# Halo rows of the synthesis step moved on chip by ScalarE copies instead of DMAs, with a re-laid edge matrix and a reordered group schedule

A Trainium2 kernel in raw Bass, reviewed for correctness before it was run.

## The reference

~~~python
import numpy as np
import jax
import jax.numpy as jnp
def _softmax(x, axis=-1):
    return jax.nn.softmax(x, axis=axis)
def _gelu(x):
    return jax.nn.gelu(x, approximate=True)
def _silu(x):
    return jax.nn.silu(x)
def _sigmoid(x):
    return jax.nn.sigmoid(x)
def _layernorm(x, axis=-1, eps=1e-5):
    m = jnp.mean(x, axis=axis, keepdims=True)
    v = jnp.var(x, axis=axis, keepdims=True)
    return (x - m) / jnp.sqrt(v + eps)
def _scatter_add(tgt, idx, src, axis=0):
    return tgt.at[idx].add(src)
def _segment_sum(src, seg, n):
    return jax.ops.segment_sum(src, seg, n)
kernel_name = 'mk_conv_seq_d1_conv_nhwc64_3f3014'
def setup_inputs(seed: int = 0):
    np.random.seed(seed)
    _w = jnp.asarray
    def _rec_inputs():
        import jax
        import jax.numpy as jnp
        _gk = jax.random.key(seed)
        x = -8.161e-05 + 0.9999 * jax.random.normal(jax.random.fold_in(_gk, 1), (8, 512, 207, 64), jnp.float32)
        return x
    x = _rec_inputs()
    def _L0_conv_setup():
        import jax, jax.numpy as jnp
        import numpy as np
        from jax import lax
        _DEC_LO = np.array([-0.010597401784997278, 0.032883011666982945, 0.030841381835986965, -0.18703481171888114, -0.02798376941698385, 0.6308807679295904, 0.7148465705525415, 0.23037781330885523], dtype=np.float32)
        _DEC_HI = np.array([-0.23037781330885523, 0.7148465705525415, -0.6308807679295904, -0.02798376941698385, 0.18703481171888114, 0.030841381835986965, -0.032883011666982945, -0.010597401784997278], dtype=np.float32)
        _L = 8
        _LEVEL = 3
        _ANA_K = jnp.asarray(np.stack([_DEC_LO[::-1].copy(), _DEC_HI[::-1].copy()]))[:, None, :]
        _SYN_K = jnp.asarray(np.stack([_DEC_LO, _DEC_HI]))[None, :, :]
        def _dwt(sig):
            out = lax.conv_general_dilated(sig[:, None, :], _ANA_K, (2,), [(_L - 2, _L - 1)], dimension_numbers=('NCH', 'OIH', 'NCH'))
            return (out[:, 0], out[:, 1])
        def _idwt(ca, cd):
            lhs = jnp.stack([ca, cd], axis=1)
            out = lax.conv_general_dilated(lhs, _SYN_K, (1,), [(1, 1)], lhs_dilation=(2,), dimension_numbers=('NCH', 'OIH', 'NCH'))
            return out[:, 0]
        key = jax.random.key(seed)
        ks = jax.random.split(key, 4)
        B, T, N, D = (8, 512, 207, 64)
        x = jax.random.normal(ks[0], (B, T, N, D), dtype=jnp.float32)
        component_weights = jax.random.normal(ks[1], (_LEVEL + 1, 1, 1, D, 1), dtype=jnp.float32) * 0.2
        proj_w = jax.random.normal(ks[2], (D, D), dtype=jnp.float32) * (1.0 / np.sqrt(D).astype(np.float32))
        proj_b = jax.random.normal(ks[3], (D,), dtype=jnp.float32) * 0.01
        return {'x': x, 'component_weights': component_weights, 'proj_w': proj_w, 'proj_b': proj_b}
    _L0_conv_all = _L0_conv_setup()
    _L0_conv_in = {k: v for k, v in _L0_conv_all.items() if k in ('component_weights', 'proj_w', 'proj_b', )}
    del _L0_conv_all
    return {
        "x": x,
        "L0_conv_component_weights": _L0_conv_in["component_weights"],
        "L0_conv_proj_w": _L0_conv_in["proj_w"],
        "L0_conv_proj_b": _L0_conv_in["proj_b"],
    }
def reference(x, L0_conv_component_weights, L0_conv_proj_w, L0_conv_proj_b):
    import jax
    import jax.numpy as jnp
    def _L0_conv_ref(x, component_weights, proj_w, proj_b):
        import jax, jax.numpy as jnp
        import numpy as np
        from jax import lax
        _DEC_LO = np.array([-0.010597401784997278, 0.032883011666982945, 0.030841381835986965, -0.18703481171888114, -0.02798376941698385, 0.6308807679295904, 0.7148465705525415, 0.23037781330885523], dtype=np.float32)
        _DEC_HI = np.array([-0.23037781330885523, 0.7148465705525415, -0.6308807679295904, -0.02798376941698385, 0.18703481171888114, 0.030841381835986965, -0.032883011666982945, -0.010597401784997278], dtype=np.float32)
        _L = 8
        _LEVEL = 3
        _ANA_K = jnp.asarray(np.stack([_DEC_LO[::-1].copy(), _DEC_HI[::-1].copy()]))[:, None, :]
        _SYN_K = jnp.asarray(np.stack([_DEC_LO, _DEC_HI]))[None, :, :]
        def _dwt(sig):
            out = lax.conv_general_dilated(sig[:, None, :], _ANA_K, (2,), [(_L - 2, _L - 1)], dimension_numbers=('NCH', 'OIH', 'NCH'))
            return (out[:, 0], out[:, 1])
        def _idwt(ca, cd):
            lhs = jnp.stack([ca, cd], axis=1)
            out = lax.conv_general_dilated(lhs, _SYN_K, (1,), [(1, 1)], lhs_dilation=(2,), dimension_numbers=('NCH', 'OIH', 'NCH'))
            return out[:, 0]
        B, T, N, D = x.shape
        sig = x.transpose(0, 2, 3, 1).reshape(-1, T)
        a = sig
        details = []
        for _ in range(_LEVEL):
            a, d = _dwt(a)
            details.append(d)
        coeffs = [a] + details[::-1]
        w = component_weights.reshape(_LEVEL + 1, D)
        enh = []
        for i, c in enumerate(coeffs):
            m = c.shape[-1]
            enh.append((c.reshape(-1, D, m) * w[i][None, :, None]).reshape(-1, m))
        rec = enh[0]
        for d in enh[1:]:
            rec = _idwt(rec[:, :d.shape[-1]], d)
        Tr = rec.shape[-1]
        if Tr > T:
            rec = rec[:, :T]
        elif Tr < T:
            rec = jnp.pad(rec, ((0, 0), (0, T - Tr)))
        xr = rec.reshape(B, N, D, T).transpose(0, 3, 1, 2)
        return x + xr @ proj_w.T + proj_b
    def _gn(v, G=32, eps=1e-5):
        B_, H_, W_, C_ = v.shape
        g = v.reshape(B_, H_, W_, G, C_ // G)
        m = jnp.mean(g, axis=(1, 2, 4), keepdims=True)
        s = jnp.var(g, axis=(1, 2, 4), keepdims=True)
        return ((g - m) / jnp.sqrt(s + eps)).reshape(v.shape)
    def _ln_c(v, eps=1e-6):
        m = jnp.mean(v, axis=-1, keepdims=True)
        s = jnp.var(v, axis=-1, keepdims=True)
        return (v - m) / jnp.sqrt(s + eps)
    def _ln_t(v, eps=1e-5):
        m = jnp.mean(v, axis=-1, keepdims=True)
        s = jnp.var(v, axis=-1, keepdims=True)
        return (v - m) / jnp.sqrt(s + eps)
    def _to_tokens(v):
        B_, H_, W_, C_ = v.shape
        return v.reshape(B_, H_ * W_, C_)
    def _from_tokens(t, like):
        return t.reshape(like.shape)
    x = _L0_conv_ref(x, L0_conv_component_weights, L0_conv_proj_w, L0_conv_proj_b)
    return x
_drawn_inputs = setup_inputs
def setup_inputs(seed=0):
    import zlib
    import numpy as np
    out = dict(_drawn_inputs(seed))
    spreads = {}
    factors = {'L0_conv_proj_b': 4.73}
    for name, (base, spread) in spreads.items():
        noise = np.random.default_rng([zlib.crc32(name.encode()), seed]).standard_normal(out[name].shape)
        drawn = base * np.exp(spread * noise) if base else spread * noise
        out[name] = jnp.asarray(drawn.astype(out[name].dtype))
    for name, factor in factors.items():
        out[name] = (out[name] * factor).astype(out[name].dtype)
    return out
~~~

## The kernel before

This version passed the check below.

~~~python
import concourse.bass as bass
from concourse import mybir
from contextlib import ExitStack
import itertools
import numpy as np
BATCH, TIME, NODES, CHANNELS = 8, 512, 207, 64
LEVELS = 3
COMPONENTS = LEVELS + 1
PERIOD = 2 ** LEVELS
WINDOW = 128
WINDOWS = TIME // WINDOW
HALF = WINDOW // 2
STEP = HALF // PERIOD
CORE = [STEP, STEP, 2 * STEP, 4 * STEP]
HALO = [6, 6, 5, 3]
HALO_COLS = sum(HALO)
HALF_COLS = HALF + HALO_COLS
QUAD = 32
PART_WINDOWS = 2
PARTS = WINDOWS // PART_WINDOWS
PART_COLS = PART_WINDOWS * WINDOW + HALO_COLS
SEAM = PART_WINDOWS * WINDOW
TAIL_AT = PART_COLS + SEAM
PAIR_COLS = TAIL_AT + QUAD
PAIR = 2 * CHANNELS
PAIRS = 4
GROUP = PAIRS * PAIR
NODE_COLS = GROUP // 2
ORDER = [2, 3, 0, 1]
PLACE = [ORDER.index(w) for w in range(WINDOWS)]
UNITS = [(2, 3), (0, 1)]
LATE, EARLY = 0, 1
EDGE_PARTS = 3
BIAS_AT = EDGE_PARTS * HALO_COLS
BIAS_PARTS = 3
SLOTS = 4
SLOT_NODES = 18
SLOT_PAIRS = SLOT_NODES // 2
SLOT = SLOT_NODES * CHANNELS
SLOTS_ALL = BATCH * NODES // SLOT_NODES
TURNS = SLOTS_ALL // SLOTS
GROUPS = SLOTS * SLOT_PAIRS // PAIRS
COEF_SETS = 3
DEC_LO = np.array([-0.010597401784997278, 0.032883011666982945, 0.030841381835986965, -0.18703481171888114,
                   -0.02798376941698385, 0.6308807679295904, 0.7148465705525415, 0.23037781330885523], np.float32)
DEC_HI = np.array([-0.23037781330885523, 0.7148465705525415, -0.6308807679295904, -0.02798376941698385,
                   0.18703481171888114, 0.030841381835986965, -0.032883011666982945, -0.010597401784997278],
                  np.float32)
def level_matrices(n):
    taps = len(DEC_LO)
    m = (n + 2 * taps - 3 - taps) // 2 + 1
    ana = np.zeros((2, m, n))
    syn = np.zeros((2, n, m))
    for f, h in enumerate((DEC_LO, DEC_HI)):
        for k in range(m):
            for j in range(taps):
                t = 2 * k + j - (taps - 2)
                if 0 <= t < n:
                    ana[f, k, t] = h[taps - 1 - j]
        for t in range(n):
            for j in range(taps):
                q = t + j - 1
                if q >= 0 and q % 2 == 0 and q // 2 < m:
                    syn[f, t, q // 2] = h[j]
    return ana, syn
def half_columns(half):
    cols = []
    for i in range(COMPONENTS):
        cols += [(i, half * CORE[i] + k) for k in range(HALO[i])]
    for i in range(COMPONENTS):
        cols += [(i, half * CORE[i] + k) for k in range(HALO[i], CORE[i])]
    for i in range(COMPONENTS):
        cols += [(i, (half + 1) * CORE[i] + k) for k in range(HALO[i])]
    return cols
def constant_matrices():
    n, to_parent, from_parent = TIME, np.eye(TIME), np.eye(TIME)
    analysis, synthesis = [], []
    for _ in range(LEVELS):
        ana, syn = level_matrices(n)
        analysis.insert(0, ana[1] @ to_parent)
        synthesis.insert(0, from_parent @ syn[1])
        to_parent, from_parent = ana[0] @ to_parent, from_parent @ syn[0]
        n = ana.shape[1]
    analysis.insert(0, to_parent)
    synthesis.insert(0, from_parent)
    half = 2
    t0 = half * HALF
    a = np.zeros((HALF, HALF_COLS), np.float32)
    for c, (i, k) in enumerate(half_columns(half)):
        a[:, c] = analysis[i][k, t0:t0 + HALF]
    own = half_columns(half)[0:HALF] + half_columns(half + 1)[0:HALF]
    s = np.stack([synthesis[i][t0:t0 + WINDOW, k] for i, k in own]).astype(np.float32)
    e = np.stack([synthesis[i][t0:t0 + WINDOW, k] for i, k in half_columns(half + 1)[HALF:]]).astype(np.float32)
    edge = np.zeros((HALF, WINDOW), np.float32)
    edge[0:BIAS_AT] = np.concatenate([e] * EDGE_PARTS)
    edge[BIAS_AT:BIAS_AT + BIAS_PARTS] = 1.0
    return np.concatenate([a, a]), s, np.concatenate([edge, edge])
def component_runs():
    cols = []
    for half in range(2 * PART_WINDOWS):
        cols += [i for i, _ in half_columns(half)[0:HALF]]
    cols += [i for i, _ in half_columns(0)[HALF:]]
    first = 0
    for i, run in itertools.groupby(cols):
        n = len(list(run))
        yield first, n, i
        first += n
def wavelet_mix(nc, x, comp_w, w_t, bias, analysis_m, synthesis_m, edge_m, out):
    fp32 = mybir.dt.float32
    fp32r = mybir.dt.float32r
    ALU = mybir.AluOpType
    ACT = mybir.ActivationFunctionType
    ENG = mybir.EngineType
    def by_window(ap):
        return ap.rearrange("b (w p) n d -> b p w (n d)", p=WINDOW)
    x_view, out_view = by_window(x), by_window(out)
    with ExitStack() as ctx:
        def sb(name, shape, dtype=fp32):
            return ctx.enter_context(nc.sbuf_tensor(name, shape, dtype))
        def pb(name, shape):
            return ctx.enter_context(nc.psum_tensor(name, shape, fp32))
        def sem(name):
            return ctx.enter_context(nc.semaphore(name))
        x_sb = sb("x_sb", [WINDOW, WINDOWS, SLOTS * SLOT])
        analysis_sb = sb("analysis_sb", [WINDOW, HALF_COLS])
        synthesis_sb = sb("synthesis_sb", [WINDOW, WINDOW])
        synthesis_hi = sb("synthesis_hi", [WINDOW, WINDOW], fp32r)
        synthesis_lo = sb("synthesis_lo", [WINDOW, WINDOW], fp32r)
        edge_sb = sb("edge_sb", [2 * HALF, WINDOW])
        edge_w = sb("edge_w", [2 * HALF, WINDOW], fp32r)
        edge_lo = sb("edge_lo", [2 * HALF, WINDOW], fp32r)
        w_sb = sb("w_sb", [PAIR, PAIR])
        comp_sb = sb("comp_sb", [PAIR, COMPONENTS])
        scale_sb = sb("scale_sb", [PAIR, PARTS, PART_COLS])
        bias_sb = sb("bias_sb", [1, GROUP])
        bias_rest = sb("bias_rest", [1, GROUP])
        bias_parts = sb("bias_parts", [1, BIAS_PARTS, GROUP], fp32r)
        coefs_sb = sb("coefs_sb", [PAIR, COEF_SETS * PAIRS, PAIR_COLS])
        proj_hi = [sb(f"proj_hi{w}", [WINDOW, GROUP], fp32r) for w in range(WINDOWS)]
        proj_lo = [sb(f"proj_lo{w}", [WINDOW, GROUP], fp32r) for w in range(WINDOWS)]
        tail_sb = sb("tail_sb", [4 * QUAD, PAIRS * QUAD])
        tail_hi = sb("tail_hi", [4 * QUAD, PAIRS * QUAD], fp32r)
        tail_lo = sb("tail_lo", [4 * QUAD, PAIRS * QUAD], fp32r)
        stack_sb = [sb(f"stack_sb{u}", [2 * HALF, GROUP], fp32r) for u in range(2)]
        coefs_ps = pb("coefs_ps", [PAIR, PARTS, 512])
        proj_ps = [pb(f"proj_ps{i}", [WINDOW, 2, 512]) for i in range(2)]
        synth_ps = [pb(f"synth_ps{i}", [WINDOW, GROUP]) for i in range(2)]
        cleared = sem("cleared")
        analysis_loaded = sem("analysis_loaded")
        comp_loaded = sem("comp_loaded")
        w_loaded = sem("w_loaded")
        bias_loaded = sem("bias_loaded")
        consts_loaded = sem("consts_loaded")
        scale_built = sem("scale_built")
        hi_built = sem("hi_built")
        lo_built = sem("lo_built")
        bias_split = sem("bias_split")
        rest_built = sem("rest_built")
        stacks_set = sem("stacks_set")
        first_loaded = [sem(f"first_loaded{i}") for i in range(3)]
        loaded = [sem(f"loaded{s}") for s in range(SLOTS)]
        stored = [sem(f"stored{s}") for s in range(SLOTS)]
        half_analysed = sem("half_analysed")
        analysed = sem("analysed")
        scaled = sem("scaled")
        seamed = sem("seamed")
        projected = sem("projected")
        hi_copied = sem("hi_copied")
        lo_copied = sem("lo_copied")
        turned = sem("turned")
        tail_hi_copied = sem("tail_hi_copied")
        tail_lo_copied = sem("tail_lo_copied")
        edge_moved = {w: sem(f"edge_moved{w}") for w in (1, 2, 3)}
        tail_moved = [sem(f"tail_moved{part}") for part in range(EDGE_PARTS)]
        half_synthesised = sem("half_synthesised")
        synthesised = sem("synthesised")
        summed = sem("summed")
        SLOT_DMAS = 2
        FIRST_NODES = [0, 4, 10, SLOT_NODES]
        EDGE_DMAS = EDGE_PARTS
        TAIL_DMAS = 4
        STACK_DMAS = 2 + 4 * BIAS_PARTS
        half_rows = [slice(0, HALF), slice(HALF, 2 * HALF)]
        node_rows = [slice(0, CHANNELS), slice(CHANNELS, 2 * CHANNELS)]
        def coefs_of(g, p):
            return coefs_sb[:, (g % COEF_SETS) * PAIRS + p, :]
        def own_cols(w):
            at = (w // PART_WINDOWS) * PART_COLS + (w % PART_WINDOWS) * WINDOW
            return slice(at, at + WINDOW)
        def proj_of(w):
            return proj_ps[PLACE[w] % 2]
        block = ctx.enter_context(nc.Block())
        @block.sync
        def _(sp):
            def slot_views(k, view, first=0, last=SLOT_NODES):
                s = k % SLOTS
                node = k * SLOT_NODES + first
                end = k * SLOT_NODES + last
                parts = []
                while node < end:
                    b, n = node // NODES, node % NODES
                    count = min(end - node, NODES - n)
                    at = s * SLOT + (node - k * SLOT_NODES) * CHANNELS
                    parts.append((view[b, :, :, n * CHANNELS:(n + count) * CHANNELS],
                                  x_sb[:, :, at:at + count * CHANNELS]))
                    node += count
                return parts
            def halves(parts):
                if len(parts) == SLOT_DMAS:
                    return parts
                (dram, slot), = parts
                return [(dram[:, 0:2, :], slot[:, 0:2, :]), (dram[:, 2:4, :], slot[:, 2:4, :])]
            def load_slot(k):
                for dram, slot in halves(slot_views(k, x_view)):
                    sp.dma_start(slot, dram).then_inc(loaded[k % SLOTS], 16)
            def store_slot(k):
                for dram, slot in halves(slot_views(k, out_view)):
                    sp.dma_start(dram, slot).then_inc(stored[k % SLOTS], 16)
            for i in range(3):
                (dram, slot), = slot_views(0, x_view, FIRST_NODES[i], FIRST_NODES[i + 1])
                sp.dma_start(slot, dram).then_inc(first_loaded[i], 16)
            sp.wait_ge(consts_loaded, 16 * 2)
            for k in range(1, SLOTS - 1):
                load_slot(k)
            for k in range(SLOTS_ALL):
                turn, s = k // SLOTS, k % SLOTS
                groups = turn * GROUPS + -(-(s + 1) * SLOT_PAIRS // PAIRS)
                sp.wait_ge(summed, groups * WINDOWS)
                store_slot(k)
                ahead = k + SLOTS - 1
                if ahead < SLOTS_ALL:
                    if k > 0:
                        before = k - 1
                        sp.wait_ge(stored[before % SLOTS], (before // SLOTS + 1) * 16 * SLOT_DMAS)
                    load_slot(ahead)
            for s in range(SLOTS):
                sp.wait_ge(stored[s], TURNS * 16 * SLOT_DMAS)
        @block.gpsimd
        def _(pool):
            pool.wait_ge(comp_loaded, 2 * 16)
            for part in range(PARTS):
                for c, n, i in component_runs():
                    last = nc.gpsimd.tensor_copy(scale_sb[:, part, c:c + n],
                                                 comp_sb[:, i:i + 1].to_broadcast([PAIR, n]))
            last.then_inc(scale_built, 1)
            def add_seam(turn, g, p):
                done = (turn * GROUPS + g) * PAIRS + p
                coefs = coefs_of(g, p)
                halo, own = coefs[:, SEAM:SEAM + HALO_COLS], coefs[:, PART_COLS:PART_COLS + HALO_COLS]
                pool.wait_ge(scaled, done + 1)
                nc.gpsimd.tensor_tensor(own, halo, own, ALU.add).then_inc(seamed, 1)
            def split_tail(turn, g):
                pool.wait_ge(tail_hi_copied, turn * GROUPS + g + 1)
                nc.gpsimd.tensor_tensor(tail_lo[:, :], tail_sb[:, :], tail_hi[:, :].bitcast(fp32),
                                        ALU.subtract).then_inc(tail_lo_copied, 1)
            def turn_of(turn, last=False):
                for g in range(GROUPS):
                    def seam_ahead(p):
                        if g + 1 < GROUPS:
                            add_seam(turn, g + 1, p)
                        elif not last:
                            add_seam(turn + 1, 0, p)
                    seam_ahead(0)
                    seam_ahead(1)
                    split_tail(turn, g)
                    seam_ahead(2)
                    seam_ahead(3)
            for p in range(PAIRS):
                add_seam(0, 0, p)
            turn_of(0)
            with nc.Fori(1, TURNS - 1, engines=(ENG.Pool,), hint_back_edge=True) as turn:
                turn_of(turn)
            turn_of(TURNS - 1, last=True)
        @block.tensor
        def _(pe):
            pe.wait_ge(analysis_loaded, 16)
            def analyse_half(w, side, start, stop):
                at = (w % PART_WINDOWS) * WINDOW + side * HALF
                return lambda cols: nc.tensor.matmul(coefs_ps[:, w // PART_WINDOWS, at:at + HALF_COLS],
                                                     x_sb[half_rows[side], w, cols], analysis_sb[half_rows[side], :],
                                                     start=start, stop=stop, skip_group_check=True)
            def pair_cols(g, p):
                local = g * PAIRS + p
                return slice(local * PAIR, (local + 1) * PAIR)
            def analyse_first(turn, g, p, first):
                local = g * PAIRS + p
                slot = local // SLOT_PAIRS
                if first and slot == 0:
                    for i in range(3):
                        if 2 * local == FIRST_NODES[i]:
                            pe.wait_ge(first_loaded[i], 16)
                elif local % SLOT_PAIRS == 0:
                    before = 0 if slot == 0 else 16 * SLOT_DMAS
                    pe.wait_ge(loaded[slot], turn * (16 * SLOT_DMAS) + before)
                if not (first and local == 0):
                    pe.wait_ge(scaled, (turn * GROUPS + g) * PAIRS + p)
                cols = pair_cols(g, p)
                analyse_half(0, 0, True, False)(cols)
                analyse_half(2, 1, True, False)(cols)
                analyse_half(1, 0, False, False)(cols)
                analyse_half(3, 1, False, False)(cols).then_inc(half_analysed, 1)
            def analyse_second(turn, g, p):
                pe.wait_ge(half_analysed, (turn * GROUPS + g) * PAIRS + (p + 1))
                cols = pair_cols(g, p)
                analyse_half(2, 0, False, False)(cols)
                analyse_half(0, 1, False, False)(cols)
                analyse_half(3, 0, False, True)(cols)
                analyse_half(1, 1, False, True)(cols).then_inc(analysed, 1)
            def project(turn, g, w, pairs, first):
                group = turn * GROUPS + g
                if pairs[0] == 0:
                    if w in UNITS[LATE]:
                        if not (first and g == 0):
                            pe.wait_ge(lo_copied, group * WINDOWS + (PLACE[w] - 1))
                    else:
                        pe.wait_ge(lo_copied, group * WINDOWS + (PLACE[w] - 1))
                        if w == ORDER[3]:
                            pe.wait_ge(turned, group + 1)
                for p in pairs:
                    if w == ORDER[0]:
                        pe.wait_ge(seamed, group * PAIRS + (p + 1))
                    for node in range(2):
                        out_cols = proj_of(w)[:, node, 0:NODE_COLS].rearrange("k (h p c) -> k h p c", h=2, p=PAIRS)
                        rows = node_rows[node]
                        mm = nc.tensor.matmul(out_cols[:, :, p, :], coefs_of(g, p)[rows, own_cols(w)],
                                              w_sb[rows, rows].rearrange("k (h c) -> k h c", h=2),
                                              start=True, stop=True, skip_group_check=True)
                if pairs[-1] == PAIRS - 1 and w != ORDER[1]:
                    mm.then_inc(projected, 1)
            def project_tail(g):
                at = (g % COEF_SETS) * PAIRS
                for node in range(2):
                    rows = node_rows[node]
                    mm = nc.tensor.matmul(proj_of(ORDER[1])[:, node, NODE_COLS:NODE_COLS + PAIRS * QUAD], w_sb[rows, :],
                                          coefs_sb[rows, at:at + PAIRS, TAIL_AT:TAIL_AT + QUAD],
                                          start=True, stop=True, skip_group_check=True)
                mm.then_inc(projected, 1)
            def products(u):
                low, high = UNITS[u]
                return [(synthesis_lo, proj_hi[low], proj_hi[high]), (synthesis_hi, proj_lo[low], proj_lo[high]),
                        (synthesis_hi, proj_hi[low], proj_hi[high])]
            def synthesise_first(turn, g, u, steps, first):
                group = turn * GROUPS + g
                if steps[0] == 0:
                    pe.wait_ge(lo_copied, group * WINDOWS + (2 * u + 2))
                    if not (first and g == 0 and u == 0):
                        pe.wait_ge(summed, group * WINDOWS + 2 * u)
                for step in steps:
                    weight, low, high = products(u)[step]
                    nc.tensor.matmul(synth_ps[0][:, :], weight[half_rows[0], :], low[half_rows[0], :],
                                     start=step == 0, stop=False, skip_group_check=True)
                    mm = nc.tensor.matmul(synth_ps[1][:, :], weight[half_rows[1], :], high[half_rows[1], :],
                                          start=step == 0, stop=False, skip_group_check=True)
                if steps[-1] == 2:
                    mm.then_inc(half_synthesised, 1)
            def synthesise_second(turn, g, u):
                group = turn * GROUPS + g
                pe.wait_ge(half_synthesised, group * 2 + (u + 1))
                for weight, low, high in products(u):
                    nc.tensor.matmul(synth_ps[1][:, :], weight[half_rows[0], :], high[half_rows[0], :],
                                     start=False, stop=False, skip_group_check=True)
                    nc.tensor.matmul(synth_ps[0][:, :], weight[half_rows[1], :], low[half_rows[1], :],
                                     start=False, stop=False, skip_group_check=True)
                if u == LATE:
                    for part in range(EDGE_PARTS):
                        pe.wait_ge(tail_moved[part], (group + 1) * (16 * TAIL_DMAS))
                    pe.wait_ge(edge_moved[3], (group + 1) * (16 * EDGE_DMAS))
                else:
                    pe.wait_ge(edge_moved[2], (group + 1) * (16 * EDGE_DMAS))
                    pe.wait_ge(edge_moved[1], (group + 1) * (16 * EDGE_DMAS))
                nc.tensor.matmul(synth_ps[1][:, :], edge_w[half_rows[0], :], stack_sb[u][half_rows[0], :],
                                 start=False, stop=True, skip_group_check=True)
                nc.tensor.matmul(synth_ps[0][:, :], edge_w[half_rows[1], :], stack_sb[u][half_rows[1], :],
                                 start=False, stop=True, skip_group_check=True).then_inc(synthesised, 1)
            def turn_of(turn, first=False, last=False):
                for g in range(GROUPS):
                    start = first and g == 0
                    behind = (turn, g - 1) if g > 0 else (turn - 1, GROUPS - 1)
                    ahead = (turn, g + 1) if g + 1 < GROUPS else (turn + 1, 0)
                    early = first and g + 1 < GROUPS
                    def first_ahead(p):
                        if not (last and g + 1 == GROUPS):
                            analyse_first(*ahead, p, early)
                    def second_ahead(p):
                        if not (last and g + 1 == GROUPS):
                            analyse_second(*ahead, p)
                    if not start:
                        synthesise_second(*behind, LATE)
                    project(turn, g, 2, [0], first)
                    first_ahead(0)
                    project(turn, g, 2, [1, 2, 3], first)
                    second_ahead(0)
                    project(turn, g, 3, [0, 1, 2, 3], first)
                    project_tail(g)
                    first_ahead(1)
                    if not start:
                        synthesise_first(*behind, EARLY, [0, 1, 2], False)
                    second_ahead(1)
                    if not start:
                        synthesise_second(*behind, EARLY)
                    project(turn, g, 0, [0], first)
                    first_ahead(2)
                    project(turn, g, 0, [1, 2, 3], first)
                    second_ahead(2)
                    project(turn, g, 1, [0, 1, 2, 3], first)
                    if start:
                        pe.wait_ge(lo_built, 2)
                        pe.wait_ge(stacks_set, 16 * STACK_DMAS)
                    synthesise_first(turn, g, LATE, [0], first)
                    first_ahead(3)
                    synthesise_first(turn, g, LATE, [1, 2], first)
                    second_ahead(3)
            for p in range(PAIRS):
                analyse_first(0, 0, p, True)
                analyse_second(0, 0, p)
            pe.wait_ge(w_loaded, 2 * 16)
            turn_of(0, first=True)
            with nc.Fori(1, TURNS - 1, engines=(ENG.PE,), hint_back_edge=True) as turn:
                turn_of(turn)
            turn_of(TURNS - 1, last=True)
            synthesise_second(TURNS - 1, GROUPS - 1, LATE)
            synthesise_first(TURNS - 1, GROUPS - 1, EARLY, [0, 1, 2], False)
            synthesise_second(TURNS - 1, GROUPS - 1, EARLY)
        @block.scalar
        def _(act):
            act.dma_start(analysis_sb[:, :], analysis_m).then_inc(analysis_loaded, 16)
            for half in node_rows:
                act.dma_start(comp_sb[half, :], comp_w).then_inc(comp_loaded, 16)
            act.wait_ge(cleared, 1)
            for half in node_rows:
                act.dma_start(w_sb[half, half], w_t).then_inc(w_loaded, 16)
            act.dma_start(synthesis_sb[:, :], synthesis_m).then_inc(consts_loaded, 16)
            act.dma_start(edge_sb[:, :], edge_m).then_inc(consts_loaded, 16)
            act.dma_start(bias_sb[:, :], bias).then_inc(bias_loaded, 16)
            act.wait_ge(consts_loaded, 16 * 2)
            nc.scalar.activation(synthesis_hi[:, :], synthesis_sb[:, :], ACT.Copy).then_inc(hi_built, 1)
            nc.scalar.activation(edge_w[:, :], edge_sb[:, :], ACT.Copy).then_inc(hi_built, 1)
            act.wait_ge(bias_loaded, 16)
            nc.scalar.activation(bias_parts[:, 0, :], bias_sb[:, :], ACT.Copy).then_inc(bias_split, 1)
            act.wait_ge(rest_built, 1)
            nc.scalar.activation(bias_parts[:, 1, :], bias_rest[:, :], ACT.Copy).then_inc(bias_split, 1)
            act.wait_ge(lo_built, 2)
            for half in range(2):
                low = slice(half * HALF + 2 * HALO_COLS, half * HALF + 3 * HALO_COLS)
                act.dma_start(edge_w[low, :].bitcast(fp32), edge_lo[low, :].bitcast(fp32)).then_inc(stacks_set, 16)
            act.wait_ge(rest_built, 2)
            act.wait_ge(cleared, 2)
            for u in range(2):
                for half in range(2):
                    for part in range(BIAS_PARTS):
                        row = half * HALF + BIAS_AT + part
                        act.dma_start(stack_sb[u][row:row + 1, :].bitcast(fp32),
                                      bias_parts[:, part, :].bitcast(fp32)).then_inc(stacks_set, 16)
            def copy_high(turn, g, w, first):
                group = turn * GROUPS + g
                act.wait_ge(projected, group * WINDOWS + (PLACE[w] + 1))
                if not (first and g == 0):
                    act.wait_ge(synthesised, group * 2 + (-1 if w in UNITS[LATE] else 0))
                    if w in edge_moved:
                        act.wait_ge(edge_moved[w], group * (16 * EDGE_DMAS))
                nc.scalar.activation(proj_hi[w][:, :].rearrange("k (n c) -> k n c", n=2),
                                     proj_of(w)[:, :, 0:NODE_COLS], ACT.Copy).then_inc(hi_copied, 1)
            def copy_tail_high(turn, g, first):
                group = turn * GROUPS + g
                act.wait_ge(turned, group + 1)
                if not (first and g == 0):
                    for part in range(EDGE_PARTS):
                        act.wait_ge(tail_moved[part], group * (16 * TAIL_DMAS))
                nc.scalar.activation(tail_hi[:, :], tail_sb[:, :], ACT.Copy).then_inc(tail_hi_copied, 1)
            def move_edge(turn, g, w, u, half, first):
                group = turn * GROUPS + g
                act.wait_ge(lo_copied, group * WINDOWS + (PLACE[w] + 1))
                if not (first and g == 0):
                    act.wait_ge(synthesised, group * 2 + (u - 1))
                for part, source in enumerate((proj_hi[w], proj_lo[w], proj_hi[w])):
                    at = half * HALF + part * HALO_COLS
                    act.dma_start(stack_sb[u][at:at + HALO_COLS, :].bitcast(fp32),
                                  source[0:HALO_COLS, :].bitcast(fp32)).then_inc(edge_moved[w], 16)
            def move_tail(turn, g, first):
                group = turn * GROUPS + g
                act.wait_ge(tail_lo_copied, group + 1)
                if not (first and g == 0):
                    act.wait_ge(synthesised, group * 2 - 1)
                for part, source in enumerate((tail_hi, tail_lo, tail_hi)):
                    at = part * HALO_COLS
                    for q in range(4):
                        act.dma_start(
                            stack_sb[LATE][at:at + HALO_COLS, q * NODE_COLS // 2:(q + 1) * NODE_COLS // 2].bitcast(fp32),
                            source[q * QUAD:q * QUAD + HALO_COLS, :].bitcast(fp32)).then_inc(tail_moved[part], 16)
            def turn_of(turn, first=False):
                for g in range(GROUPS):
                    behind = (turn, g - 1) if g > 0 else (turn - 1, GROUPS - 1)
                    if not (first and g == 0):
                        move_edge(*behind, 1, EARLY, 1, first and g == 1)
                    copy_high(turn, g, 2, first)
                    copy_high(turn, g, 3, first)
                    move_edge(turn, g, 3, LATE, 1, first)
                    move_edge(turn, g, 2, EARLY, 0, first)
                    copy_tail_high(turn, g, first)
                    move_tail(turn, g, first)
                    copy_high(turn, g, 0, first)
                    copy_high(turn, g, 1, first)
            turn_of(0, first=True)
            with nc.Fori(1, TURNS, engines=(ENG.Activation,), hint_back_edge=True) as turn:
                turn_of(turn)
            move_edge(TURNS - 1, GROUPS - 1, 1, EARLY, 1, False)
        @block.vector
        def _(dve):
            nc.vector.memset(w_sb[:, :], 0.0).then_inc(cleared, 1)
            nc.vector.memset(coefs_sb[:, :, TAIL_AT + HALO_COLS:PAIR_COLS], 0.0)
            nc.vector.memset(stack_sb[0][:, :].bitcast(fp32), 0.0)
            nc.vector.memset(stack_sb[1][:, :].bitcast(fp32), 0.0).then_inc(cleared, 1)
            dve.wait_ge(scale_built, 1)
            def scale_pair(turn, g, p, first):
                group = turn * GROUPS + g
                dve.wait_ge(analysed, group * PAIRS + (p + 1))
                if p == 0 and not (first and g < COEF_SETS):
                    dve.wait_ge(projected, (group - COEF_SETS + 1) * WINDOWS)
                nc.vector.tensor_tensor(
                    coefs_of(g, p)[:, 0:PARTS * PART_COLS].rearrange("c (two k) -> c two k", two=PARTS),
                    coefs_ps[:, :, 0:PART_COLS], scale_sb[:, :, :], ALU.mult).then_inc(scaled, 1)
            def split_low(turn, g, w):
                dve.wait_ge(hi_copied, (turn * GROUPS + g) * WINDOWS + (PLACE[w] + 1))
                by_node = "k (n c) -> k n c"
                nc.vector.tensor_tensor(proj_lo[w][:, :].rearrange(by_node, n=2), proj_of(w)[:, :, 0:NODE_COLS],
                                        proj_hi[w][:, :].bitcast(fp32).rearrange(by_node, n=2),
                                        ALU.subtract).then_inc(lo_copied, 1)
            def turn_tail(turn, g, first):
                group = turn * GROUPS + g
                dve.wait_ge(projected, group * WINDOWS + 2)
                if not (first and g == 0):
                    dve.wait_ge(tail_lo_copied, group)
                for node in range(2):
                    rows = node_rows[node]
                    last = nc.vector.transpose(tail_sb[rows, :],
                                               proj_of(ORDER[1])[rows, node, NODE_COLS:NODE_COLS + PAIRS * QUAD])
                last.then_inc(turned, 1)
            def add_window(turn, g, w):
                group = turn * GROUPS + g
                dve.wait_ge(synthesised, group * 2 + (PLACE[w] // 2 + 1))
                cols = x_sb[:, w, g * GROUP:(g + 1) * GROUP].rearrange("t (p q c) -> t q p c", p=PAIRS, q=4)
                rec = synth_ps[PLACE[w] % 2][:, :].rearrange("t (q p c) -> t q p c", p=PAIRS, q=4)
                nc.vector.tensor_tensor(cols, rec, cols, ALU.add).then_inc(summed, 1)
            def turn_of(turn, first=False, last=False):
                for g in range(GROUPS):
                    behind = (turn, g - 1) if g > 0 else (turn - 1, GROUPS - 1)
                    ahead = (turn, g + 1) if g + 1 < GROUPS else (turn + 1, 0)
                    def scale_ahead(p):
                        if not (last and g + 1 == GROUPS):
                            scale_pair(*ahead, p, first)
                    def add_behind(w):
                        if not (first and g == 0):
                            add_window(*behind, w)
                    add_behind(2)
                    add_behind(3)
                    scale_ahead(0)
                    split_low(turn, g, 2)
                    split_low(turn, g, 3)
                    scale_ahead(1)
                    turn_tail(turn, g, first)
                    add_behind(0)
                    add_behind(1)
                    scale_ahead(2)
                    split_low(turn, g, 0)
                    split_low(turn, g, 1)
                    scale_ahead(3)
            for p in range(PAIRS):
                scale_pair(0, 0, p, True)
            dve.wait_ge(hi_built, 2)
            nc.vector.tensor_tensor(synthesis_lo[:, :], synthesis_sb[:, :], synthesis_hi[:, :].bitcast(fp32),
                                    ALU.subtract).then_inc(lo_built, 1)
            nc.vector.tensor_tensor(edge_lo[:, :], edge_sb[:, :], edge_w[:, :].bitcast(fp32),
                                    ALU.subtract).then_inc(lo_built, 1)
            dve.wait_ge(bias_split, 1)
            nc.vector.tensor_tensor(bias_rest[:, :], bias_sb[:, :], bias_parts[:, 0, :].bitcast(fp32),
                                    ALU.subtract).then_inc(rest_built, 1)
            dve.wait_ge(bias_split, 2)
            nc.vector.tensor_tensor(bias_parts[:, 2, :], bias_rest[:, :], bias_parts[:, 1, :].bitcast(fp32),
                                    ALU.subtract).then_inc(rest_built, 1)
            turn_of(0, first=True)
            with nc.Fori(1, TURNS - 1, engines=(ENG.DVE,), hint_back_edge=True) as turn:
                turn_of(turn)
            turn_of(TURNS - 1, last=True)
            for w in ORDER:
                add_window(TURNS - 1, GROUPS - 1, w)
def kernel(x, L0_conv_component_weights, L0_conv_proj_w, L0_conv_proj_b):
    import concourse.bacc as bacc
    from concourse.bass_utils import run_bass_kernel_spmd
    analysis_m, synthesis_m, edge_m = constant_matrices()
    arrays = {
        "x": np.ascontiguousarray(x),
        "comp_w": np.ascontiguousarray(np.asarray(L0_conv_component_weights).reshape(COMPONENTS, CHANNELS).T),
        "w_t": np.ascontiguousarray(np.asarray(L0_conv_proj_w).T),
        "bias": np.tile(np.asarray(L0_conv_proj_b).reshape(1, 2, 1, QUAD), (2, 1, PAIRS, 1)).reshape(1, GROUP),
        "analysis_m": analysis_m,
        "synthesis_m": synthesis_m,
        "edge_m": edge_m,
    }
    nc = bacc.Bacc("TRN2", target_bir_lowering=False, num_devices=1)
    args = [nc.dram_tensor(name, a.shape, mybir.dt.from_np(a.dtype), kind="ExternalInput").ap()
            for name, a in arrays.items()]
    out = nc.dram_tensor("out", (BATCH, TIME, NODES, CHANNELS), mybir.dt.float32, kind="ExternalOutput").ap()
    wavelet_mix(nc, *args, out)
    result = run_bass_kernel_spmd(nc, [arrays], core_ids=[0])
    return result.results[0]["out"]
~~~

## The change

The edge and tail halo rows that feed the synthesis accumulation were copied into `stack_sb` by many small DMAs per group. This version copies them with ScalarE activations, so the blocks move to the 32-partition starts `HIGH_AT` and `LOW_AT`, and the low part of the edge matrix becomes a second matmul with `edge_lo`. Single-step semaphores replace the DMA counts. `split_low` of window 1 and `move_edge` of window 2 slide into the next group, and each window's projection runs unbroken.

~~~diff
--- before.py
+++ after.py
@@ -29,10 +29,10 @@
 ORDER = [2, 3, 0, 1]
 PLACE = [ORDER.index(w) for w in range(WINDOWS)]
 UNITS = [(2, 3), (0, 1)]
 LATE, EARLY = 0, 1
-EDGE_PARTS = 3
-BIAS_AT = EDGE_PARTS * HALO_COLS
+HIGH_AT, LOW_AT = 0, QUAD
+BIAS_AT = HALO_COLS
 BIAS_PARTS = 3
 SLOTS = 4
 SLOT_NODES = 18
 SLOT_PAIRS = SLOT_NODES // 2
@@ -90,12 +90,14 @@
         a[:, c] = analysis[i][k, t0:t0 + HALF]
     own = half_columns(half)[0:HALF] + half_columns(half + 1)[0:HALF]
     s = np.stack([synthesis[i][t0:t0 + WINDOW, k] for i, k in own]).astype(np.float32)
     e = np.stack([synthesis[i][t0:t0 + WINDOW, k] for i, k in half_columns(half + 1)[HALF:]]).astype(np.float32)
-    edge = np.zeros((HALF, WINDOW), np.float32)
-    edge[0:BIAS_AT] = np.concatenate([e] * EDGE_PARTS)
-    edge[BIAS_AT:BIAS_AT + BIAS_PARTS] = 1.0
-    return np.concatenate([a, a]), s, np.concatenate([edge, edge])
+    edge = np.zeros((HALF, 2, WINDOW), np.float32)
+    edge[HIGH_AT:HIGH_AT + HALO_COLS, 0] = e
+    edge[LOW_AT:LOW_AT + HALO_COLS, 0] = e
+    edge[BIAS_AT:BIAS_AT + BIAS_PARTS, 0] = 1.0
+    edge[HIGH_AT:HIGH_AT + HALO_COLS, 1] = e
+    return np.concatenate([a, a]), s, np.concatenate([edge, edge]).reshape(2 * HALF, 2 * WINDOW)
 def component_runs():
     cols = []
     for half in range(2 * PART_WINDOWS):
         cols += [i for i, _ in half_columns(half)[0:HALF]]
@@ -125,10 +127,10 @@
         analysis_sb = sb("analysis_sb", [WINDOW, HALF_COLS])
         synthesis_sb = sb("synthesis_sb", [WINDOW, WINDOW])
         synthesis_hi = sb("synthesis_hi", [WINDOW, WINDOW], fp32r)
         synthesis_lo = sb("synthesis_lo", [WINDOW, WINDOW], fp32r)
-        edge_sb = sb("edge_sb", [2 * HALF, WINDOW])
-        edge_w = sb("edge_w", [2 * HALF, WINDOW], fp32r)
+        edge_sb = sb("edge_sb", [2 * HALF, 2, WINDOW])
+        edge_hi = sb("edge_hi", [2 * HALF, 2, WINDOW], fp32r)
         edge_lo = sb("edge_lo", [2 * HALF, WINDOW], fp32r)
         w_sb = sb("w_sb", [PAIR, PAIR])
         comp_sb = sb("comp_sb", [PAIR, COMPONENTS])
         scale_sb = sb("scale_sb", [PAIR, PARTS, PART_COLS])
@@ -170,17 +172,17 @@
         turned = sem("turned")
         tail_hi_copied = sem("tail_hi_copied")
         tail_lo_copied = sem("tail_lo_copied")
         edge_moved = {w: sem(f"edge_moved{w}") for w in (1, 2, 3)}
-        tail_moved = [sem(f"tail_moved{part}") for part in range(EDGE_PARTS)]
+        tail_moved = sem("tail_moved")
         half_synthesised = sem("half_synthesised")
         synthesised = sem("synthesised")
         summed = sem("summed")
         SLOT_DMAS = 2
         FIRST_NODES = [0, 4, 10, SLOT_NODES]
-        EDGE_DMAS = EDGE_PARTS
-        TAIL_DMAS = 4
-        STACK_DMAS = 2 + 4 * BIAS_PARTS
+        EDGE_MOVES = 2
+        TAIL_MOVES = 2 * 4
+        STACK_DMAS = 4 * BIAS_PARTS
         half_rows = [slice(0, HALF), slice(HALF, 2 * HALF)]
         node_rows = [slice(0, CHANNELS), slice(CHANNELS, 2 * CHANNELS)]
         def coefs_of(g, p):
             return coefs_sb[:, (g % COEF_SETS) * PAIRS + p, :]
@@ -361,18 +363,19 @@
                                      start=False, stop=False, skip_group_check=True)
                     nc.tensor.matmul(synth_ps[0][:, :], weight[half_rows[1], :], low[half_rows[1], :],
                                      start=False, stop=False, skip_group_check=True)
                 if u == LATE:
-                    for part in range(EDGE_PARTS):
-                        pe.wait_ge(tail_moved[part], (group + 1) * (16 * TAIL_DMAS))
-                    pe.wait_ge(edge_moved[3], (group + 1) * (16 * EDGE_DMAS))
+                    pe.wait_ge(tail_moved, (group + 1) * TAIL_MOVES)
+                    pe.wait_ge(edge_moved[3], (group + 1) * EDGE_MOVES)
                 else:
-                    pe.wait_ge(edge_moved[2], (group + 1) * (16 * EDGE_DMAS))
-                    pe.wait_ge(edge_moved[1], (group + 1) * (16 * EDGE_DMAS))
-                nc.tensor.matmul(synth_ps[1][:, :], edge_w[half_rows[0], :], stack_sb[u][half_rows[0], :],
-                                 start=False, stop=True, skip_group_check=True)
-                nc.tensor.matmul(synth_ps[0][:, :], edge_w[half_rows[1], :], stack_sb[u][half_rows[1], :],
-                                 start=False, stop=True, skip_group_check=True).then_inc(synthesised, 1)
+                    pe.wait_ge(edge_moved[2], (group + 1) * EDGE_MOVES)
+                    pe.wait_ge(edge_moved[1], (group + 1) * EDGE_MOVES)
+                for weight, stop in ((edge_lo[:, :], False), (edge_hi[:, 0, :], True)):
+                    nc.tensor.matmul(synth_ps[1][:, :], weight[half_rows[0], :], stack_sb[u][half_rows[0], :],
+                                     start=False, stop=stop, skip_group_check=True)
+                    mm = nc.tensor.matmul(synth_ps[0][:, :], weight[half_rows[1], :], stack_sb[u][half_rows[1], :],
+                                          start=False, stop=stop, skip_group_check=True)
+                mm.then_inc(synthesised, 1)
             def turn_of(turn, first=False, last=False):
                 for g in range(GROUPS):
                     start = first and g == 0
                     behind = (turn, g - 1) if g > 0 else (turn - 1, GROUPS - 1)
@@ -385,11 +388,10 @@
                         if not (last and g + 1 == GROUPS):
                             analyse_second(*ahead, p)
                     if not start:
                         synthesise_second(*behind, LATE)
-                    project(turn, g, 2, [0], first)
                     first_ahead(0)
-                    project(turn, g, 2, [1, 2, 3], first)
+                    project(turn, g, 2, [0, 1, 2, 3], first)
                     second_ahead(0)
                     project(turn, g, 3, [0, 1, 2, 3], first)
                     project_tail(g)
                     first_ahead(1)
@@ -397,11 +399,10 @@
                         synthesise_first(*behind, EARLY, [0, 1, 2], False)
                     second_ahead(1)
                     if not start:
                         synthesise_second(*behind, EARLY)
-                    project(turn, g, 0, [0], first)
                     first_ahead(2)
-                    project(turn, g, 0, [1, 2, 3], first)
+                    project(turn, g, 0, [0, 1, 2, 3], first)
                     second_ahead(2)
                     project(turn, g, 1, [0, 1, 2, 3], first)
                     if start:
                         pe.wait_ge(lo_built, 2)
@@ -429,21 +430,17 @@
             act.wait_ge(cleared, 1)
             for half in node_rows:
                 act.dma_start(w_sb[half, half], w_t).then_inc(w_loaded, 16)
             act.dma_start(synthesis_sb[:, :], synthesis_m).then_inc(consts_loaded, 16)
-            act.dma_start(edge_sb[:, :], edge_m).then_inc(consts_loaded, 16)
+            act.dma_start(edge_sb[:, :, :].rearrange("k v t -> k (v t)"), edge_m).then_inc(consts_loaded, 16)
             act.dma_start(bias_sb[:, :], bias).then_inc(bias_loaded, 16)
             act.wait_ge(consts_loaded, 16 * 2)
             nc.scalar.activation(synthesis_hi[:, :], synthesis_sb[:, :], ACT.Copy).then_inc(hi_built, 1)
-            nc.scalar.activation(edge_w[:, :], edge_sb[:, :], ACT.Copy).then_inc(hi_built, 1)
+            nc.scalar.activation(edge_hi[:, :, :], edge_sb[:, :, :], ACT.Copy).then_inc(hi_built, 1)
             act.wait_ge(bias_loaded, 16)
             nc.scalar.activation(bias_parts[:, 0, :], bias_sb[:, :], ACT.Copy).then_inc(bias_split, 1)
             act.wait_ge(rest_built, 1)
             nc.scalar.activation(bias_parts[:, 1, :], bias_rest[:, :], ACT.Copy).then_inc(bias_split, 1)
-            act.wait_ge(lo_built, 2)
-            for half in range(2):
-                low = slice(half * HALF + 2 * HALO_COLS, half * HALF + 3 * HALO_COLS)
-                act.dma_start(edge_w[low, :].bitcast(fp32), edge_lo[low, :].bitcast(fp32)).then_inc(stacks_set, 16)
             act.wait_ge(rest_built, 2)
             act.wait_ge(cleared, 2)
             for u in range(2):
                 for half in range(2):
@@ -455,55 +452,52 @@
                 group = turn * GROUPS + g
                 act.wait_ge(projected, group * WINDOWS + (PLACE[w] + 1))
                 if not (first and g == 0):
                     act.wait_ge(synthesised, group * 2 + (-1 if w in UNITS[LATE] else 0))
-                    if w in edge_moved:
-                        act.wait_ge(edge_moved[w], group * (16 * EDGE_DMAS))
                 nc.scalar.activation(proj_hi[w][:, :].rearrange("k (n c) -> k n c", n=2),
                                      proj_of(w)[:, :, 0:NODE_COLS], ACT.Copy).then_inc(hi_copied, 1)
-            def copy_tail_high(turn, g, first):
-                group = turn * GROUPS + g
-                act.wait_ge(turned, group + 1)
-                if not (first and g == 0):
-                    for part in range(EDGE_PARTS):
-                        act.wait_ge(tail_moved[part], group * (16 * TAIL_DMAS))
+            def copy_tail_high(turn, g):
+                act.wait_ge(turned, turn * GROUPS + g + 1)
                 nc.scalar.activation(tail_hi[:, :], tail_sb[:, :], ACT.Copy).then_inc(tail_hi_copied, 1)
             def move_edge(turn, g, w, u, half, first):
                 group = turn * GROUPS + g
                 act.wait_ge(lo_copied, group * WINDOWS + (PLACE[w] + 1))
                 if not (first and g == 0):
                     act.wait_ge(synthesised, group * 2 + (u - 1))
-                for part, source in enumerate((proj_hi[w], proj_lo[w], proj_hi[w])):
-                    at = half * HALF + part * HALO_COLS
-                    act.dma_start(stack_sb[u][at:at + HALO_COLS, :].bitcast(fp32),
-                                  source[0:HALO_COLS, :].bitcast(fp32)).then_inc(edge_moved[w], 16)
+                for at, source in ((HIGH_AT, proj_hi[w]), (LOW_AT, proj_lo[w])):
+                    rows = slice(half * HALF + at, half * HALF + at + HALO_COLS)
+                    nc.scalar.activation(stack_sb[u][rows, :], source[0:HALO_COLS, :].bitcast(fp32),
+                                         ACT.Copy).then_inc(edge_moved[w], 1)
             def move_tail(turn, g, first):
                 group = turn * GROUPS + g
-                act.wait_ge(tail_lo_copied, group + 1)
+                act.wait_ge(tail_hi_copied, group + 1)
                 if not (first and g == 0):
                     act.wait_ge(synthesised, group * 2 - 1)
-                for part, source in enumerate((tail_hi, tail_lo, tail_hi)):
-                    at = part * HALO_COLS
+                for at, source in ((HIGH_AT, tail_hi), (LOW_AT, tail_lo)):
+                    if source is tail_lo:
+                        act.wait_ge(tail_lo_copied, group + 1)
                     for q in range(4):
-                        act.dma_start(
-                            stack_sb[LATE][at:at + HALO_COLS, q * NODE_COLS // 2:(q + 1) * NODE_COLS // 2].bitcast(fp32),
-                            source[q * QUAD:q * QUAD + HALO_COLS, :].bitcast(fp32)).then_inc(tail_moved[part], 16)
+                        cols = slice(q * PAIRS * QUAD, (q + 1) * PAIRS * QUAD)
+                        nc.scalar.activation(stack_sb[LATE][at:at + HALO_COLS, cols],
+                                             source[q * QUAD:q * QUAD + HALO_COLS, :].bitcast(fp32),
+                                             ACT.Copy).then_inc(tail_moved, 1)
             def turn_of(turn, first=False):
                 for g in range(GROUPS):
                     behind = (turn, g - 1) if g > 0 else (turn - 1, GROUPS - 1)
                     if not (first and g == 0):
+                        move_edge(*behind, 2, EARLY, 0, first and g == 1)
                         move_edge(*behind, 1, EARLY, 1, first and g == 1)
                     copy_high(turn, g, 2, first)
                     copy_high(turn, g, 3, first)
                     move_edge(turn, g, 3, LATE, 1, first)
-                    move_edge(turn, g, 2, EARLY, 0, first)
-                    copy_tail_high(turn, g, first)
+                    copy_tail_high(turn, g)
                     move_tail(turn, g, first)
                     copy_high(turn, g, 0, first)
                     copy_high(turn, g, 1, first)
             turn_of(0, first=True)
             with nc.Fori(1, TURNS, engines=(ENG.Activation,), hint_back_edge=True) as turn:
                 turn_of(turn)
+            move_edge(TURNS - 1, GROUPS - 1, 2, EARLY, 0, False)
             move_edge(TURNS - 1, GROUPS - 1, 1, EARLY, 1, False)
         @block.vector
         def _(dve):
             nc.vector.memset(w_sb[:, :], 0.0).then_inc(cleared, 1)
@@ -550,8 +544,10 @@
                             scale_pair(*ahead, p, first)
                     def add_behind(w):
                         if not (first and g == 0):
                             add_window(*behind, w)
+                    if not (first and g == 0):
+                        split_low(*behind, 1)
                     add_behind(2)
                     add_behind(3)
                     scale_ahead(0)
                     split_low(turn, g, 2)
@@ -561,16 +557,15 @@
                     add_behind(0)
                     add_behind(1)
                     scale_ahead(2)
                     split_low(turn, g, 0)
-                    split_low(turn, g, 1)
                     scale_ahead(3)
             for p in range(PAIRS):
                 scale_pair(0, 0, p, True)
             dve.wait_ge(hi_built, 2)
             nc.vector.tensor_tensor(synthesis_lo[:, :], synthesis_sb[:, :], synthesis_hi[:, :].bitcast(fp32),
                                     ALU.subtract).then_inc(lo_built, 1)
-            nc.vector.tensor_tensor(edge_lo[:, :], edge_sb[:, :], edge_w[:, :].bitcast(fp32),
+            nc.vector.tensor_tensor(edge_lo[:, :], edge_sb[:, 1, :], edge_hi[:, 1, :].bitcast(fp32),
                                     ALU.subtract).then_inc(lo_built, 1)
             dve.wait_ge(bias_split, 1)
             nc.vector.tensor_tensor(bias_rest[:, :], bias_sb[:, :], bias_parts[:, 0, :].bitcast(fp32),
                                     ALU.subtract).then_inc(rest_built, 1)
@@ -580,8 +575,9 @@
             turn_of(0, first=True)
             with nc.Fori(1, TURNS - 1, engines=(ENG.DVE,), hint_back_edge=True) as turn:
                 turn_of(turn)
             turn_of(TURNS - 1, last=True)
+            split_low(TURNS - 1, GROUPS - 1, 1)
             for w in ORDER:
                 add_window(TURNS - 1, GROUPS - 1, w)
 def kernel(x, L0_conv_component_weights, L0_conv_proj_w, L0_conv_proj_b):
     import concourse.bacc as bacc
~~~

## The check

The check is the build for the chip, then a run in the instruction-level simulator with its race detector on. The run must end, and the outputs must be finite and agree with the reference within bounds. The ways it can end:

A. it passes
B. a data race: two accesses to the same memory (SBUF, PSUM or DRAM) that nothing orders, a PSUM bank conflict among them
C. a semaphore race: a wait that different increments can meet, or an increment or clear that is not ordered with a wait and can change what the wait sees
D. deadlock or hang: instructions wait on each other for ever, whether the build finds the cycle, the simulator stops, or the run times out
E. NaN or inf turns up in an output or on the way
F. wrong values: finite, but they differ from the reference by more than the check allows
G. a read of memory that was never written or still holds another tile's data, or an access out of bounds
H. the build refuses the kernel: no space, an operand or instruction that the hardware rules do not allow, or a check of the builder such as low-precision accumulation
I. the chip stops the program with an error

## The review, before the run

Notation: group g, previous group b = g-1. `synthesised` reaches 2g+1 after LATE and 2g+2 after EARLY. There are 23 turns of 9 groups.

**Same-engine hazards on ScalarE (least trusted).** `copy_high` lost its `edge_moved` wait, because the reader of `proj_hi` is now ScalarE itself.
- Windows 1 and 3 remain ordered by semaphores. `copy_high(g,3)` waits for `synthesised` 2g-1, which PE reaches only after `edge_moved[3]` ≥ 2g. `copy_high(g,1)` waits for 2g, which follows `edge_moved[1]`.
- `tail_hi` is covered likewise. `copy_high(g,2)` has already waited for 2g-1, which follows `tail_moved`.
- Window 2 is different. `move_edge(*behind, 2, EARLY, 0, …)` reads `proj_hi[2]`, and `copy_high(turn, g, 2, first)` soon overwrites it. Its wait of 2g-1 does not include `edge_moved[2]`, so only program order separates them.
- That hazard is write-after-read on an in-order engine. The Trainium skill ("PSUM — Partial Sum Buffer") calls the ScalarE queue strict FIFO, and the older read streams ahead of the newer write. The stale same-engine case in "VectorE: DVE Perf Modes" is read-after-write.
- Same-engine read-after-write is guarded. `move_tail` waits on `tail_hi_copied`, and `move_edge` waits on `lo_copied`, which follows `hi_copied`.
- `split_low(g,2)` rewrites `proj_lo[2]` after `hi_copied` from a ScalarE instruction later than `move_edge(b,2)`. The earlier version already relied on a later increment covering earlier work (`stack_sb[0]` memset, then `cleared`).

**stack_sb.** PE reads it, and ScalarE rewrites it after `synthesised` group*2+(u-1), the previous use of the same u. Bias DMAs touch rows 20–22 of each half. Copies touch rows 0–19 and 32–51. The other rows stay zero from the memset, which `cleared` ≥ 2 orders.

**Counts.** `move_edge` makes 2 increments per call and PE waits (group+1)*2. `move_tail` makes 2×4 = 8 and PE waits (group+1)*8. `STACK_DMAS` is 2×2×3 = 12. Each new counter has one incrementing engine, so no other increments can satisfy a wait early.

**Deferred split_low(b,1).** `lo_copied` still counts windows 2, 3, 0, 1. `project(g,2)` needs 4g-1 and writes `proj_ps[0]`. `project(g,3)` needs 4g, which covers the late read of `proj_ps[1]`. `synthesise_first(b, EARLY)` needs 4g. No bank gains an unordered reader.

**Deadlock.**
- PE EARLY synthesis in g needs both leading `move_edge` calls. The second needs `split_low(b,1)`, which needs `copy_high(b,1)` and PE work in b.
- PE LATE synthesis of b needs `move_tail(b)`, then Pool `split_tail(b)`, then `scaled` for pair 1 and `turned`, all in b.
- `first_ahead(0)` needs the last scale in b and, at a slot's first pair, that slot's load. No cycle exists.
- The tail of the run has the matching `split_low` and two `move_edge` calls.

**PE row groups.** The edge matmuls send half 0 to `synth_ps[1]` and half 1 to `synth_ps[0]`, as the preceding swapped products do. Different row groups therefore never write one bank unordered.

**Constants and numerics.** Variant 0 holds e at rows 0 and 32 and ones at 20–22. Variant 1 holds only e at row 0, so `edge_lo` is zero elsewhere. The sum is still hi·hi + hi·lo + lo·hi plus three bias parts. Copying rounded fp32r values changes nothing. PE sees both edge tensors through `hi_built`, then `lo_built` ≥ 2.

**Shapes.** `edge_m` is 128×256 and matches the flattened `edge_sb`. Tail columns q*128 are unchanged. Copies start at partitions 0, 32, 64 or 96 and span 20, within one quadrant.

**Uninitialised reads and space.** All edge rows are written, and SBUF grows by about 1 KiB per partition.

**First-turn guards.** The EARLY `move_edge` calls for group 0 run at `first and g == 1` and skip the `synthesised` wait. Later groups wait.

Chances: A 0.75, B 0.13, C 0.02, D 0.03, E 0.01, F 0.03, G 0.01, H 0.02, I 0.00.
Forecast: A.

## The result

The version failed with a data race.

~~~text
RaceCondition: Single-core race (core 0)
WRITE(proj_hi2) without proper synchronization with prior op READ(proj_hi2) which is Activation instruction #40, but this WRITE is only synchronized with Activation instructions through #39.
Prior Instruction I-4766 : ACT Activation wait:S[lo_copied]>=1 out=[dt.float32r@stack_sb1_set:[[512, 20], [1, 512]]] in=[dt.float32@proj_hi2_set:[[512, 20], [1, 512]], 0, 1, 0] func=ActivationFunctionType.Copy  update:S[edge_moved2]++1
Current Instruction I-4773 : ACT Activation wait:S[synthesised]>=1 out=[dt.float32r@proj_hi2_set:[[512, 128], [1, 512]]] in=[dt.float32@proj_ps0_set:[[1024, 128], [512, 2], [1, 256]], 0, 1, 0] func=ActivationFunctionType.Copy  update:S[hi_copied]++1
~~~

## The repair

A later version passed the same check. Against the failing version:

~~~diff
--- before.py
+++ after.py
@@ -453,10 +453,15 @@
                 act.wait_ge(projected, group * WINDOWS + (PLACE[w] + 1))
                 if not (first and g == 0):
                     act.wait_ge(synthesised, group * 2 + (-1 if w in UNITS[LATE] else 0))
+                    if w in edge_moved:
+                        act.wait_ge(edge_moved[w], group * EDGE_MOVES)
                 nc.scalar.activation(proj_hi[w][:, :].rearrange("k (n c) -> k n c", n=2),
                                      proj_of(w)[:, :, 0:NODE_COLS], ACT.Copy).then_inc(hi_copied, 1)
-            def copy_tail_high(turn, g):
-                act.wait_ge(turned, turn * GROUPS + g + 1)
+            def copy_tail_high(turn, g, first):
+                group = turn * GROUPS + g
+                act.wait_ge(turned, group + 1)
+                if not (first and g == 0):
+                    act.wait_ge(tail_moved, group * TAIL_MOVES)
                 nc.scalar.activation(tail_hi[:, :], tail_sb[:, :], ACT.Copy).then_inc(tail_hi_copied, 1)
             def move_edge(turn, g, w, u, half, first):
                 group = turn * GROUPS + g
@@ -489,7 +494,7 @@
                     copy_high(turn, g, 2, first)
                     copy_high(turn, g, 3, first)
                     move_edge(turn, g, 3, LATE, 1, first)
-                    copy_tail_high(turn, g)
+                    copy_tail_high(turn, g, first)
                     move_tail(turn, g, first)
                     copy_high(turn, g, 0, first)
                     copy_high(turn, g, 1, first)
~~~

## Why

**The pair.** Both instructions are on ScalarE.
- The read is the first activation of `move_edge(*behind, 2, EARLY, 0, first and g == 1)`. It copies rows of `proj_hi[2]` into `stack_sb[1]`.
- The write is `copy_high(turn, g, 2, first)`, which refills `proj_hi[2]` for the next group.

**Which trip.** The read waits for `lo_copied` ≥ 1, which is group*4 + PLACE[2] + 1 with group 0. The write waits for `synthesised` ≥ 1, which is 2*1 - 1 with group 1. So this is turn 0, g = 1, the first time the pair can occur.

**The count.** Count ScalarE activations and DMA starts in code order, leaving waits out.
- Setup: 4 activations, 8 constant DMA starts, 12 bias DMA starts, 24 in all.
- Group 0: 2 copies (25, 26), `move_edge` of window 3 (27, 28), `copy_tail_high` (29), `move_tail` (30 to 37), 2 copies (38, 39).
- Group 1: `move_edge` of window 2 (40, 41), `move_edge` of window 1 (42, 43), then `copy_high` of window 2.

The read is then #40, as the message says. The numbering rule itself is not shown, but this count fits.

**What the write has proof of.**
- `synthesised` ≥ 1 follows `edge_moved[3]` ≥ 2 and `tail_moved` ≥ 8, which reach #37.
- `projected` ≥ 5 follows PE's wait for `lo_copied` ≥ 3, hence the third `hi_copied`, #38.
- The earlier wait of `move_edge` for window 1 is `lo_copied` ≥ 4. It follows the fourth `hi_copied`, #39.

Nothing reaches #40. PE waits on `edge_moved[2]` only in the EARLY synthesis, which raises `synthesised` to 2. The checker does not accept ScalarE program order in its place.

**Two edits make the fault together.** One removed `act.wait_ge(edge_moved[w], group * (16 * EDGE_DMAS))`. The other moved window 2's `move_edge` to the head of the next group. In its old place, ahead of `move_tail`, the later `tail_moved` increments would have covered its reads through `synthesised` (not run). The gap recurs in every group after the first; the tool stopped at the first.

**The repair.** The line `act.wait_ge(edge_moved[w], group * EDGE_MOVES)` removes the fault. For window 2 in group 1 it asks for 2, and only the two activations of that `move_edge` can supply those. Both must have completed before `proj_hi[2]` is rewritten. That orders the accesses; it does not merely silence the tool. It cannot hang, because ScalarE issues both earlier and they do not depend on this copy.

The same line also protects `proj_lo[2]`. `split_low` for group 1 follows `hi_copied` ≥ 5, now after #41. In the failing version that increment also came from an instruction after #41, so by the counting above the pair was covered there too (not run).

**Lines that do not bear on the message.**
- For windows 3 and 1 the new wait adds no ordering. `synthesised` ≥ 2g-1 and 2g already follow `edge_moved[3]` and `edge_moved[1]` at 2g.
- `act.wait_ge(tail_moved, group * TAIL_MOVES)` and the new `first` argument are also redundant. `copy_high` of window 2 has already waited for a `synthesised` value that follows `tail_moved` at 8g.

The repair was run only as a whole. A version with the window 2 wait alone is not run. No output of the failing version is shown, so whether its values were right is open.

## On a chip

Harm on a chip looks unlikely, though no chip run is shown. By the Trainium skill, "ScalarE: Activation LUTs", back-to-back ACTIVATEs overlap by only about 93 ns, while a 512-column one with immediate scale and bias takes about 610 ns. By the code three such copies stand between the read and the overwrite, so this is mainly a checker objection, though no skill page promises that the bare pair is safe.

## The review in hindsight

The review found the exact pair. It wrote that the wait of 2g-1 "does not include `edge_moved[2]`, so only program order separates them", and gave B 0.13. It then closed the suspicion with "That hazard is write-after-read on an in-order engine".

That step assumed two things without checking. One was that a strict FIFO queue keeps the older read ahead of the newer write; of this the page it cites states the queue order alone. The other was that the race detector excuses write-after-read because the measured stale case was read-after-write. The check is what the detector accepts, not what the timing probably allows.

The precedent it offered, the `stack_sb[0]` memset followed by `cleared`, was for another pair, `split_low` rewriting `proj_lo[2]`. There another engine waits on a later increment, and nothing in the message speaks against that step. For the write to `proj_hi[2]` no wait reaches the read at all.

The code gave warning. The diff deletes the one wait that named this pair. It also adds `act.wait_ge(tail_hi_copied, group + 1)`, where ScalarE waits on its own increment. The review proved a semaphore path for windows 1 and 3 and for the tail, so window 2 stood alone as the one buffer without a path.

## What to carry to other kernels

When a DMA is replaced by an instruction on the engine that later overwrites the source, do not drop the completion wait on the strength of program order. This race detector reported a same-engine write after read that no semaphore path covered. For each wait removed, name the increment that now proves the old reader finished, and redo this after any call is moved, because the move can take the reader past the increment that used to cover it.
